# A change to a kernel

A Trainium2 kernel in raw Bass. Each change is traced through the code before it is run; then its result is given, and at the end why.

## The inputs

From the reference program:

~~~python
kernel_name = 'mk_lm_tower_d1_tok_ids768_r4_418d0b'
~~~

The reference program's inputs, by name, type and shape:

~~~text
x: int32 [16, 256]
L0_tok_basin_coords: float32 [32000, 64]
L0_tok_proj_w: float32 [192, 64]
L0_tok_norm_w: float32 [192]
L0_attn_Wq: float32 [192, 192]
L0_attn_bq: float32 [192]
L0_attn_Wk: float32 [192, 192]
L0_attn_bk: float32 [192]
L0_attn_Wv: float32 [192, 192]
L0_attn_bv: float32 [192]
L0_attn_Wc: float32 [192, 192]
L0_attn_bc: float32 [192]
L0_ffn_w_fc_sh: float32 [192, 192]
L0_ffn_w_proj_sh: float32 [192, 192]
L0_ffn_w1: float32 [8, 192, 192]
L0_ffn_w2: float32 [8, 192, 192]
L0_ffn_router_w: float32 [8, 192]
L0_ffn_balance_bias: float32 [8]
~~~

## The kernel

This version passes the check below. Parts that the changes do not touch are left out, as marked.

~~~python
import concourse.bass as bass
from concourse import mybir
from contextlib import ExitStack
P = 128
D = 192
KD = 64
DR = D - P
VOCAB = 32000
BATCH, SEQ = 16, 256
GT = 512
STEPS = BATCH * SEQ // GT
TR = GT // P
SG = GT // SEQ
QT = SEQ // P
NE = 8
HID = (NE + 1) * D
NCH = -(-HID // P)
ECH = NE * D // P
HP = NCH * P
LAG = 3
NU = 3
SCALE = float(D) ** -0.5
EPS_RMS, EPS_LN, EPS_TOP = 1e-8, 1e-5, 1e-20
BIG = 3.0e38
class Group:
    def __init__(self, i, off):
        self.n = 2 * i + off if off else 2 * i
        self.par = off % 2
        self.half = i + off // 2 if off // 2 else i
    def of(self, each, k):
        return self.n * each + k if k else self.n * each
def tower_kernel(nc, x, coords, w_proj, norm_w, w_qk, b_qk, w_v, b_v, w_c, b_c, w_up, w_down, w_router, b_bal, out):
    f32, f32r, i32 = mybir.dt.float32, mybir.dt.float32r, mybir.dt.int32
    ALU, ACT, AX = mybir.AluOpType, mybir.ActivationFunctionType, mybir.AxisListType
    ids_v = x.rearrange("b s -> (b s)").rearrange("(n p r) -> p n r", p=P, r=TR)
    out_v = out.rearrange("b s d -> (b s d)").rearrange("(n p f) -> n p f", p=P, f=TR * D)
    comb_dram = nc.dram_tensor("comb_scratch", (2, TR, NE, P), f32).ap()
    ctx = ExitStack()
    with ctx:
        def sb(name, shape, dt=f32):
            return ctx.enter_context(nc.sbuf_tensor(name, shape, dt))
        def sem(name):
            return ctx.enter_context(nc.semaphore(name))
        ident = sb("ident", [P, P])
# ... lines 45 to 56 left out
        BVC = sb("BVC", [P, 2 * D], f32r)
# ... lines 58 to 62 left out
        G = [sb(f"G{i}", [P, TR, KD]) for i in range(2)]
# ... lines 64 to 72 left out
        QB, KB = sb("QB", [P, 2, GT], f32r), sb("KB", [P, 2, GT], f32r)
# ... lines 74 to 87 left out
        h2 = [sb(f"h2{i}", [P, TR, D]) for i in range(2)]
        st2 = sb("st2", [P, TR, 6])
        mm2 = sb("mm2", [P, 6, TR])
        ve2 = sb("ve2", [P, TR])
        s2 = sb("s2", [P, TR])
        Z0h, Z0l, Z1 = [[sb(f"Z{s}_{i}", [P, GT], f32r) for i in range(2)] for s in ("0h", "0l", "1")]
        rt = sb("rt", [P, 14, TR, NE])
        rm = sb("rm", [P, 12, TR])
        combT = sb("combT", [P, P])
        combB = [sb(f"combB{i}", [P, ECH, GT]) for i in range(2)]
        OUT = [t[:, :, :].rearrange("p a b -> p (a b)")[:, 0:TR * D] for t in combB]
        R = [sb(f"R{i}", [P, GT]) for i in range(2)]
        U = [sb(f"U{i}", [P, GT]) for i in range(2)]
        Uh, Ul = [[sb(f"U{s}{i}", [P, GT], f32r) for i in range(NU)] for s in ("h", "l")]
# ... lines 102 to 104 left out
        def raw(base, n):
            at[0] += n
            assert at[0] <= ECH * GT
            return base[:, at[0] - n:at[0]]
# ... lines 109 to 117 left out
        def bank(name):
            return ctx.enter_context(nc.psum_tensor(name, [P, 512], f32))
        A = [bank("A0"), bank("A1")]
        B = [bank("B0"), bank("B1")]
        UB = [bank("U0p"), bank("U1p")]
        AC = [bank("acc0"), bank("acc1")]
        def two(t):
            return t[:, 0:2 * D].rearrange("p (a d) -> p a d", a=2)
        def halves(t):
            return t[:, 0:2 * P].rearrange("q (c p) -> q c p", c=2)
        def pair(t):
            return t[:, :].rearrange("q (c o p) -> q o c p", c=2, o=2)
        def pair_tok(t):
            return t[:, :].rearrange("q (p c o) -> q o c p", c=2, o=2)
# ... lines 132 to 150 left out
        s_xn = sem("normed")
# ... lines 152 to 163 left out
        s_ex = sem("exps_made")
# ... lines 165 to 175 left out
        s_p2 = sem("pool_second_scale_steps")
        s_xn2 = sem("second_normed")
# ... lines 178 to 181 left out
        s_lg = sem("logit_halves_added")
# ... lines 183 to 187 left out
        s_cs = sem("combine_copied")
        s_cd = sem("combine_stored")
        s_cb = [[sem(f"combine_spread{i}_{g}") for g in range(NE // 2)] for i in range(2)]
        s_up = sem("pe_up_made")
        s_r = sem("relu_made")
        s_t = sem("hidden_weighted")
        s_u = sem("hidden_squared")
        s_uh = sem("hidden_hi_made")
        s_ul = sem("hidden_lo_made")
        s_dn = sem("pe_down_made")
        s_ot = sem("output_made")
        s_out = sem("output_stored")
        NRC = 18
        GT_, E_, RMS_, BN_, XN_, XT_, QK_, V_, S_, EXP_, PT_ = 0, 1, 2, 3, 4, 5, (6, 7, 8), (9, 12), (9, 10), (10, 11), (11, 12)
        Y_, WC_, XN2_, ZT_, RT_, ROUTE_, ROOT_, CT_ = (0, 1), 2, 3, 4, 5, (5, 6, 7), 8, 9
        GATHER_ = (5, 7, 10, 12)
        block = ctx.enter_context(nc.Block())
        def schedule(eng, step):
            step(Group(0, 0), None, None, None)
            step(Group(0, 1), Group(0, 0), None, None)
            step(Group(0, 2), Group(0, 1), Group(0, 0), None)
            step(Group(0, 3), Group(0, 2), Group(0, 1), Group(0, 0))
            with eng.Fori(1, STEPS // 2 - 1) as i:
                step(Group(i, 2), Group(i, 1), Group(i, 0), Group(i, -1))
                step(Group(i, 3), Group(i, 2), Group(i, 1), Group(i, 0))
            last = STEPS // 2 - 1
            step(None, Group(last, 1), Group(last, 0), Group(last, -1))
            step(None, None, Group(last, 1), Group(last, 0))
            step(None, None, None, Group(last, 1))
        def chunk_at(k, lag, m, t):
            return (k - lag, m) if k >= lag else (k - lag + NCH, t)
        def downs_at(k, m, t):
            late = {0: (ECH - 1, ECH), 1: (ECH + 1,)}
            at = [(k - LAG, m)] if k >= LAG else [(j, t) for j in late.get(k, ())]
            return [(j, g) for j, g in at if g is not None]
        @block.sync
        def _(sp):
            sp.dma_start(ids[:, :, :], ids_v).then_inc(s_ids, 16)
            for half in (0, KD):
                sp.dma_start(rPJ[half:half + KD, :], w_proj).then_inc(s_raw[0], 16)
            sp.dma_start(normw[:, :], norm_w.partition_broadcast(P)).then_inc(s_raw[0], 16)
            sp.dma_start(rQK0, w_qk[0:P, :]).then_inc(s_raw[1], 16)
            for half in (0, KD):
                sp.dma_start(rQK1[half:half + DR, :], w_qk[P:D, :]).then_inc(s_raw[1], 16)
            sp.dma_start(bqk[:, :], b_qk).then_inc(s_raw[1], 16)
            sp.dma_start(rWV0, w_v[0:P, :]).then_inc(s_raw[2], 16)
            sp.dma_start(rRW0, w_router[0:P, :]).then_inc(s_raw[2], 16)
            for half in (0, KD):
                sp.dma_start(rWV1[half:half + DR, :], w_v[P:D, :]).then_inc(s_raw[2], 16)
                sp.dma_start(rRW1[half:half + DR, :], w_router[P:D, :]).then_inc(s_raw[2], 16)
            sp.dma_start(balb[:, :], b_bal.partition_broadcast(P)).then_inc(s_raw[2], 16)
            sp.wait_ge(s_zero, 2)
            sp.dma_start(rWC[:, 0:D], w_c[0:P, :]).then_inc(s_raw[2], 16)
            sp.dma_start(rWC[:, D:2 * D], w_c[KD:KD + P, :]).then_inc(s_raw[2], 16)
            sp.dma_start(rWC[0:KD, 2 * D:3 * D], w_c[P:D, :]).then_inc(s_raw[2], 16)
            sp.dma_start(rWC[KD:P, 3 * D:4 * D], w_c[0:KD, :]).then_inc(s_raw[2], 16)
            for row in (0, 32):
                sp.dma_start(rB[row:row + 1, 0:D], b_v.rearrange("(a n) -> a n", a=1)).then_inc(s_raw[2], 16)
                sp.dma_start(rB[row:row + 1, D:2 * D], b_c.rearrange("(a n) -> a n", a=1)).then_inc(s_raw[2], 16)
            sp.dma_start(rUP0, w_up[0:P, :]).then_inc(s_raw[3], 16)
            for half in (0, KD):
                sp.dma_start(rUP1[half:half + DR, :], w_up[P:D, :]).then_inc(s_raw[3], 16)
            sp.dma_start(rDN.rearrange("p (c n) -> p c n", c=NCH),
                         w_down.rearrange("(c p) n -> p c n", p=P)).then_inc(s_raw[3], 16)
            def step(a, b, m, t):
                if t is not None:
                    sp.wait_ge(s_ot, t.of(2, 2))
                    sp.dma_start(out_v[t.n, :, :], OUT[t.par]).then_inc(s_out, 16)
                if b is not None:
                    sp.wait_ge(s_cs, b.of(1, 1))
                    sp.dma_start(comb_dram[b.par].rearrange("r e p -> (r e) p"), combT[P - TR * NE:P, :]).then_inc(s_cd, 16)
                    sp.wait_ge(s_cd, b.of(16, 16))
                    if t is not None:
                        sp.wait_ge(s_out, t.of(16, 16))
                    for g in range(NE // 2):
                        for lo, hi, j, odd in ((0, P, 0, 0), (0, KD, 1, 0), (KD, P, 1, 1), (0, P, 2, 1)):
                            sp.dma_start(combB[b.par][lo:hi, 3 * g + j, :].rearrange("q (r p) -> q r p", r=TR),
                                         comb_dram[b.par, :, 2 * g + odd, :].partition_broadcast(hi - lo))\
                              .then_inc(s_cb[b.par][g], 16)
            schedule(sp, step)
            sp.wait_ge(s_out, 16 * STEPS)
        @block.gpsimd
        def _(pool):
            pool.memset(rWC, 0.0).then_inc(s_zero, 1)
            pool.memset(rB, 0.0).then_inc(s_zero, 1)
            pool.memset(ident[:, :], 0.0).then_inc(s_const, 1)
            pool.wait_ge(s_const, 1)
            pool.affine_select(out=ident[:, :], in_=ident[:, :], compare_op=ALU.not_equal, fill=1.0, base=0,
# ... lines 276 to 278 left out
            for e in range(NE):
                pool.memset(rank[:, :, e:e + 1], float(NE - e)).then_inc(s_const, 1)
            def gather(g, r):
                if r == 0:
                    pool.tensor_copy(row_now[g.par][:, :], rows[:, g.n, :]).then_inc(s_rowc, 1)
                    pool.wait_ge(s_rowc, g.of(1, 1))
                    if not (isinstance(g.n, int) and g.n < 2):
                        pool.wait_ge(s_gt, g.of(1, -1))
                pool.indirect_dma_start(out=G[g.par][:, r, :], out_offset=None, in_=coords,
                                        in_offset=bass.IndirectOffsetOnAxis(ap=row_now[g.par][:, r:r + 1], axis=0))\
                    .then_inc(s_gath[g.par], 16)
# ... lines 290 to 293 left out
            def step(a, b, m, t, following):
                for k in range(NCH):
                    if a is not None and k == RMS_:
                        pool.wait_ge(s_sq, a.of(2, 2))
                        pool.tensor_scalar(sA[:, 0, :], ss[:, :], 1.0 / D, EPS_RMS, ALU.mult, ALU.add).then_inc(s_ps, 1)
                        pool.wait_ge(s_ps, a.of(7, 1))
                        pool.tensor_tensor(sr1[a.par][:, :], sA[:, 0, :], nhalf[:, :], ALU.pow).then_inc(s_ps, 1)
                        pool.wait_ge(s_ps, a.of(7, 2))
                        pool.tensor_tensor(sA[:, 1, :], sr1[a.par][:, :], sr1[a.par][:, :], ALU.mult).then_inc(s_ps, 1)
                        pool.wait_ge(s_ps, a.of(7, 3))
                    if a is not None and k == XN_:
                        pool.wait_ge(s_mv, a.of(3, 3))
                        pool.tensor_tensor(sA[:, 2, :], sA[:, 1, :], mm[:, 5, :], ALU.mult).then_inc(s_ps, 1)
                        pool.wait_ge(s_ps, a.of(7, 4))
                        pool.tensor_scalar(sA[:, 3, :], sA[:, 2, :], 1.0 / D, EPS_LN, ALU.mult, ALU.add).then_inc(s_ps, 1)
                        pool.wait_ge(s_ps, a.of(7, 5))
                        pool.tensor_tensor(sA[:, 0, :], sA[:, 3, :], nhalf[:, :], ALU.pow).then_inc(s_ps, 1)
                        pool.wait_ge(s_ps, a.of(7, 6))
                        pool.tensor_tensor(sscl[:, :], sA[:, 0, :], sr1[a.par][:, :], ALU.mult).then_inc(s_ps, 1)
                    if b is not None and k == XN2_:
                        pool.wait_ge(s_mv2, b.of(3, 3))
                        pool.tensor_scalar(ve2[:, :], mm2[:, 5, :], 1.0 / D, EPS_LN, ALU.mult, ALU.add).then_inc(s_p2, 1)
                        pool.wait_ge(s_p2, b.of(2, 1))
                        pool.tensor_tensor(s2[:, :], ve2[:, :], nhalf[:, :], ALU.pow).then_inc(s_p2, 1)
                    if b is not None and k == ROOT_:
                        pool.wait_ge(s_comb, b.of(1, 1))
                        pool.tensor_tensor(rm[:, 10:12, :], rm[:, 8:10, :],
                                           phalf[:, 0:1].unsqueeze(2).to_broadcast([P, 2, TR]), ALU.pow).then_inc(s_root, 1)
                        pool.wait_ge(s_root, b.of(3, 1))
                        pool.tensor_tensor(rt[:, 11:13, :, :], rt[:, 6:11:4, :, :],
                                           rm[:, 10:12, :].unsqueeze(3).to_broadcast([P, 2, TR, NE]), ALU.mult).then_inc(s_root, 1)
                        pool.wait_ge(s_root, b.of(3, 2))
                        pool.tensor_tensor(rt[:, 13, :, :], rt[:, 11, :, :], rt[:, 12, :, :], ALU.add).then_inc(s_root, 1)
                    if m is not None and k < ECH:
                        if k % 3 == 0:
                            pool.wait_ge(s_cb[m.par][k // 3], m.half * 64 + 64)
                        pool.wait_ge(s_r, m.of(NCH, k + 1))
                        if t is not None or k >= 2:
                            pool.wait_ge(s_ul, m.of(NCH, k - 1))
                        pool.tensor_tensor(U[k % 2][:, :], R[k % 2][:, :], combB[m.par][:, k, :], ALU.mult)\
                            .then_inc(s_t, 1)
                    if following is not None and k in GATHER_:
                        gather(following, GATHER_.index(k))
# ... lines 337 to 349 left out
        def pieces(rawt, hi, lo, n, w=GT):
            return [(rawt[:, c:min(c + w, n)], hi[:, c:min(c + w, n)], lo[:, c:min(c + w, n)]) for c in range(0, n, w)]
# ... lines 352 to 354 left out
        qk_w = pieces(rQK0, QK0h, QK0l, 2 * D) + pieces(rQK1, QK1h, QK1l, 2 * D)
        rest_w = (pieces(rWV0, WV0h, WV0l, D) + pieces(rWV1, WV1h, WV1l, D) +
                  pieces(rWC, flatC[0], flatC[1], 4 * D, 4 * D) +
                  [(r, w[:, 0, :], w[:, 1, :]) for r, w in ((rRW0, RW0), (rRW1, RW1))])
        mlp_w = pieces(rUP0, UP0h, UP0l, HP) + pieces(rUP1, UP1h, UP1l, HP) + pieces(rDN, flatD[0], flatD[1], NCH * D)
        QK_LOADS, REST_LOADS, MLP_LOADS = 4, 15, 4
        QKW_, RESTW_, MLPW_ = 4, 6, 7
        N_PROJ = len(proj_w)
        N_QK = N_PROJ + len(qk_w)
        N_REST = N_QK + len(rest_w) + 1
        N_ALL = N_REST + len(mlp_w)
        def mlp_split_at(k):
            slots, n = NCH - MLPW_, k - MLPW_
            lo, hi = [x * len(mlp_w) // slots for x in (n, n + 1)]
            return [(N_REST + x, mlp_w[x]) for x in range(lo, hi)] if k >= MLPW_ else []
        @block.scalar
        def _(act):
            act.preload_act_table(ACT.Exp)
            act.wait_ge(s_raw[0], 48)
            for src, hi, lo in proj_w:
                act.activation(hi, src, ACT.Copy).then_inc(s_whi, 1)
            def split(k):
                if k == QKW_:
                    act.wait_ge(s_raw[1], 16 * QK_LOADS)
                    for src, hi, lo in qk_w:
                        act.activation(hi, src, ACT.Copy).then_inc(s_whi, 1)
                if k == RESTW_:
                    act.wait_ge(s_raw[2], 16 * REST_LOADS)
                    for src, hi, lo in rest_w:
                        act.activation(hi, src, ACT.Copy).then_inc(s_whi, 1)
                    act.activation(BVC[:, :], rB, ACT.Copy).then_inc(s_whi, 1)
                if k == MLPW_:
                    act.wait_ge(s_raw[3], 16 * MLP_LOADS)
                for n, (src, hi, lo) in mlp_split_at(k):
                    act.activation(hi, src, ACT.Copy).then_inc(s_whi, 1)
            def step(a, b, m, t):
                for k in range(NCH):
                    if a is not None and b is None:
                        split(k)
                    j, g = chunk_at(k, 1, m, t)
                    if g is not None:
                        if j < ECH:
                            act.wait_ge(s_t, g.of(ECH, j + 1))
                            act.activation(U[j % 2][:, :], U[j % 2][:, :], ACT.Square).then_inc(s_u, 1)
                        else:
                            act.wait_ge(s_r, g.of(NCH, j + 1))
                            act.wait_ge(s_ul, g.of(NCH, j - 1))
                            act.activation(U[j % 2][:, :], R[j % 2][:, :], ACT.Square).then_inc(s_u, 1)
                    if a is not None:
                        if k == GT_:
                            act.wait_ge(s_gt, a.of(1, 1))
                            for o in range(2):
                                last = act.activation(pair(GTs)[0:KD, o], halves(A[0])[o * KD:(o + 1) * KD], ACT.Copy)
                            last.then_inc(s_gth, 1)
# ... lines 409 to 415 left out
                        if k == XT_:
                            act.wait_ge(s_xt, a.of(2, 1))
                            act.activation(X0h[:, :].rearrange("q (p r) -> q p r", r=TR),
                                           A[1][:, :].rearrange("q (r p) -> q p r", r=TR), ACT.Copy).then_inc(s_xh, 1)
                            act.wait_ge(s_xt, a.of(2, 2))
                            for o in range(2):
# ... lines 422 to 435 left out
                        for c in range(2):
                            if k == V_[c]:
                                act.wait_ge(s_v, a.of(2, c + 1))
                                act.activation(Vh[:, 2 * c:2 * c + 2, :], two(A[c]), ACT.Copy).then_inc(s_vh, 1)
                            if k == EXP_[c]:
                                act.wait_ge(s_nb, a.of(2, c + 1))
                                for q in range(QT):
                                    last = act.activation(Pr[:, c, q, :], B[c][:, q * SEQ:(q + 1) * SEQ], ACT.Exp,
                                                          bias=nb[:, c, q:q + 1], scale=SCALE,
                                                          accum_out=rs[:, c, q:q + 1])
                                last.then_inc(s_ex, 1)
                            if k == PT_[c]:
                                act.wait_ge(s_pt, a.of(2, c + 1))
                                act.activation(PTh[:, c, :, :], B[c][:, :].rearrange("p (t q) -> p t q", t=QT), ACT.Copy)\
                                   .then_inc(s_pth, 1)
                    if b is not None:
# ... lines 452 to 454 left out
                                act.wait_ge(s_ri, b.of(2, c + 1))
                                for q in range(QT):
                                    last = act.activation(Yh[:, q, :, c, :],
                                                          two(B[c])[:, q, :].rearrange("p (a c) -> p c a", c=3),
                                                          ACT.Identity, scale=ri[:, c, q:q + 1])
                                last.then_inc(s_yh, 1)
                        if k == ZT_:
                            act.wait_ge(s_zt, b.of(2, 1))
                            act.activation(Z0h[b.par][:, :], B[0][:, :], ACT.Copy).then_inc(s_zh, 1)
                            act.wait_ge(s_zt, b.of(2, 2))
                            for o in range(2):
                                last = act.activation(pair(Z1[b.par])[0:DR, o], halves(B[1])[o * DR:(o + 1) * DR], ACT.Copy)
                            last.then_inc(s_zh, 1)
                        if k == RT_:
                            act.wait_ge(s_lg, b.of(1, 1))
                            act.activation(rt[:, 0, :, :], rt[:, 13, :, :], ACT.Exp, scale=-1.0).then_inc(s_re, 1)
                        if k == CT_:
                            act.wait_ge(s_ct, b.of(1, 1))
                            if not (isinstance(b.n, int) and b.n == 0):
                                act.wait_ge(s_cd, b.of(16, 0))
                            act.activation(combT[P - TR * NE:P, :], B[1][P - TR * NE:P, 0:P], ACT.Copy).then_inc(s_cs, 1)
                    if g is not None:
                        act.wait_ge(s_u, g.of(NCH, j + 1))
                        if j >= NU:
                            act.wait_ge(s_dn, g.of(NCH, j - NU + 1))
                        elif not (isinstance(g.n, int) and g.n == 0):
                            act.wait_ge(s_dn, g.of(NCH, (-1, 0, -2)[j]))
                        act.activation(Uh[j % NU][:, :], U[j % 2][:, :], ACT.Copy).then_inc(s_uh, 1)
                    if m is not None:
                        act.wait_ge(s_up, m.of(NCH, k + 1))
                        if t is not None or k >= 2:
                            act.wait_ge(s_u, m.of(NCH, k - 1))
                        act.activation(R[k % 2][:, :], UB[k % 2][:, :], ACT.Relu).then_inc(s_r, 1)
            schedule(act, step)
        @block.vector
        def _(dve):
            dve.memset(ones[:, :].bitcast(f32), 1.0).then_inc(s_ones, 1)
            dve.memset(K1l[KD:P, :].bitcast(f32), 0.0).then_inc(s_ones, 1)
            dve.wait_ge(s_ids, 16)
# ... lines 494 to 502 left out
            def lows(made, pieces):
                for n, (src, hi, lo) in enumerate(pieces):
                    dve.wait_ge(s_whi, made + n + 1)
                    dve.tensor_tensor(lo, src, hi.bitcast(f32), ALU.subtract).then_inc(s_wlo, 1)
            lows(0, proj_w)
            def split(k):
                if k == QKW_:
                    lows(N_PROJ, qk_w)
                if k == RESTW_:
                    lows(N_QK, rest_w)
                    dve.wait_ge(s_whi, N_REST)
                    dve.tensor_tensor(BVC[32:33, :], rB[32:33, :], BVC[32:33, :].bitcast(f32), ALU.subtract).then_inc(s_wlo, 1)
                for n, piece in mlp_split_at(k):
                    lows(n, [piece])
            def step(a, b, m, t):
                for k in range(NCH):
                    if a is not None and b is None:
                        split(k)
                    if t is not None and k == WC_:
                        dve.wait_ge(s_dn, t.of(NCH, NCH))
                        for c in range(2):
                            dve.tensor_tensor(OUT[t.par][:, 2 * c * D:(2 * c + 2) * D].rearrange("p (r d) -> p r d", r=2), two(AC[c]),
                                              h2[t.par][:, 2 * c:2 * c + 2, :], ALU.add).then_inc(s_ot, 1)
                    if a is not None:
                        if k == GT_:
# ... lines 528 to 537 left out
                        if k == XT_:
                            dve.wait_ge(s_xh, a.of(2, 1))
                            dve.tensor_tensor(X0l[:, :].rearrange("q (p r) -> q p r", r=TR),
                                              A[1][:, :].rearrange("q (r p) -> q p r", r=TR),
                                              X0h[:, :].bitcast(f32).rearrange("q (p r) -> q p r", r=TR),
                                              ALU.subtract).then_inc(s_xl, 1)
                            dve.wait_ge(s_xh, a.of(2, 2))
                            for o in range(2):
# ... lines 546 to 562 left out
                        for c in range(2):
                            if k == V_[c]:
                                dve.wait_ge(s_vh, a.of(2, c + 1))
                                dve.tensor_tensor(Vl[:, 2 * c:2 * c + 2, :], two(A[c]),
                                                  Vh[:, 2 * c:2 * c + 2, :].bitcast(f32), ALU.subtract).then_inc(s_vl, 1)
                            if k == PT_[c]:
                                dve.wait_ge(s_pth, a.of(2, c + 1))
                                dve.tensor_tensor(PTl[:, c, :, :], B[c][:, :].rearrange("p (t q) -> p t q", t=QT),
                                                  PTh[:, c, :, :].bitcast(f32), ALU.subtract).then_inc(s_ptl, 1)
                    if b is not None:
                        for c in range(2):
# ... lines 574 to 589 left out
                                last.then_inc(s_h2, 1)
                                dve.wait_ge(s_h2, b.of(2, c + 1))
                                for r in (2 * c, 2 * c + 1):
                                    last = dve.bn_stats(st2[:, r, :], h2[b.par][:, r, :])
                            last.then_inc(s_st2, 1)
                            moments(b, st2, mm2, s_st2, s_mv2)
                        if k == RT_:
                            dve.wait_ge(s_rt, b.of(1, 1))
                            dve.tensor_reduce(rt[:, 13, :, :], B[0][:, 0:2 * TR * NE].rearrange("p (r a e) -> p r e a", r=TR, a=2),
                                              AX.X, ALU.add).then_inc(s_lg, 1)
                        if k == ZT_:
                            dve.wait_ge(s_zh, b.of(2, 1))
                            dve.tensor_tensor(Z0l[b.par][:, :], B[0][:, :], Z0h[b.par][:, :].bitcast(f32), ALU.subtract)\
                               .then_inc(s_zl, 1)
                            dve.wait_ge(s_zh, b.of(2, 2))
                            for o in range(2):
                                last = dve.tensor_tensor(pair(Z1[b.par])[DR:P, o], halves(B[1])[o * DR:(o + 1) * DR],
                                                         pair(Z1[b.par])[0:DR, o].bitcast(f32), ALU.subtract)
                            last.then_inc(s_zl, 1)
                    if b is not None:
                        if k == XN2_:
                            dve.wait_ge(s_p2, b.of(2, 2))
                            normed(h2[b.par], mm2[:, 3, :], s2).then_inc(s_xn2, 1)
                    j, g = chunk_at(k, 1, m, t)
                    if g is not None:
                        dve.wait_ge(s_uh, g.of(NCH, j + 1))
                        dve.tensor_tensor(Ul[j % NU][:, :], U[j % 2][:, :], Uh[j % NU][:, :].bitcast(f32), ALU.subtract)\
                           .then_inc(s_ul, 1)
                    if b is not None:
                        if k in ROUTE_:
                            route(b, ROUTE_.index(k))
                    if a is not None:
                        if k == BN_:
                            dve.wait_ge(s_fw, a.of(2, 2))
                            for r in range(TR):
# ... lines 625 to 627 left out
                        if k == XN_:
                            dve.wait_ge(s_ps, a.of(7, 7))
                            normed(Fw[a.par], mm[:, 3, :], sscl).then_inc(s_xn, 1)
                        for c in range(2):
                            if k == S_[c]:
# ... lines 633 to 637 left out
                            if k == EXP_[c]:
                                dve.wait_ge(s_ex, a.of(2, c + 1))
                                dve.reciprocal(ri[:, c, :], rs[:, c, :]).then_inc(s_ri, 1)
            def normed(src, mean, scale):
                for r in range(TR):
                    c, odd = r // 2, r % 2
                    for lo, hi, at in (((0, P, 2 * P), (P, D, D)) if odd else ((0, D, 0),)):
                        last = dve.tensor_scalar(xn[:, c, at:at + hi - lo], src[:, r, lo:hi], mean[:, r:r + 1],
                                                 scale[:, r:r + 1], ALU.subtract, ALU.mult)
                return last
            def moments(g, stats, to, s_in, s_to):
                dve.wait_ge(s_in, g.of(1, 1))
                dve.tensor_tensor(to[:, 0, :], stats[:, :, 1], stats[:, :, 4], ALU.add)
                dve.tensor_tensor(to[:, 1, :], stats[:, :, 1], stats[:, :, 4], ALU.subtract)
                dve.tensor_tensor(to[:, 2, :], stats[:, :, 2], stats[:, :, 5], ALU.add).then_inc(s_to, 1)
                dve.wait_ge(s_to, g.of(3, 1))
                dve.tensor_scalar(to[:, 3, :], to[:, 0, :], 0.5, None, ALU.mult)
                dve.tensor_tensor(to[:, 4, :], to[:, 1, :], to[:, 1, :], ALU.mult).then_inc(s_to, 1)
                dve.wait_ge(s_to, g.of(3, 2))
                dve.scalar_tensor_tensor(to[:, 5, :], to[:, 4, :], D / 4.0, to[:, 2, :], ALU.mult, ALU.add).then_inc(s_to, 1)
            def route(b, part):
                c = (0, 6, 12)[part]
                def link(ins):
                    nonlocal c
                    c += 1
                    ins.then_inc(s_rc, 1)
                    dve.wait_ge(s_rc, b.of(NRC, c))
                def wide(i):
                    return rm[:, i, :].unsqueeze(2).to_broadcast([P, TR, NE])
                def largest(one, sel):
                    link(dve.tensor_reduce(rm[:, 2 * one, :], rt[:, sel, :, :], AX.X, ALU.max))
                    link(dve.tensor_tensor(rt[:, 4 + 4 * one, :, :], rt[:, sel, :, :], wide(2 * one), ALU.is_equal))
                if part == 0:
                    dve.wait_ge(s_re, b.of(1, 1))
                    link(dve.tensor_scalar(rt[:, 1, :, :], rt[:, 0, :, :], 1.0, None, ALU.add))
                    link(dve.reciprocal(rt[:, 2, :, :], rt[:, 1, :, :]))
                    link(dve.tensor_tensor(rt[:, 3, :, :], rt[:, 2, :, :],
                                           balb[:, :].unsqueeze(1).to_broadcast([P, TR, NE]), ALU.add))
                    largest(0, 3)
                    link(dve.tensor_tensor(rt[:, 5, :, :], rt[:, 4, :, :], rank[:, :, :], ALU.mult))
                    assert c == 6, c
                if part == 1:
                    link(dve.tensor_reduce(rm[:, 1, :], rt[:, 5, :, :], AX.X, ALU.max))
                    link(dve.tensor_tensor(rt[:, 6, :, :], rt[:, 5, :, :], wide(1), ALU.is_equal))
                    link(dve.scalar_tensor_tensor(rt[:, 7, :, :], rt[:, 6, :, :], -BIG, rt[:, 3, :, :], ALU.mult, ALU.add))
                    largest(1, 7)
                    link(dve.tensor_tensor(rt[:, 9, :, :], rt[:, 8, :, :], rank[:, :, :], ALU.mult))
                    assert c == 12, c
                if part == 2:
                    link(dve.tensor_reduce(rm[:, 3, :], rt[:, 9, :, :], AX.X, ALU.max))
                    link(dve.tensor_tensor(rt[:, 10, :, :], rt[:, 9, :, :], wide(3), ALU.is_equal))
                    link(dve.tensor_tensor(rt[:, 11:13, :, :], rt[:, 6:11:4, :, :],
                                           rt[:, 2, :, :].unsqueeze(1).to_broadcast([P, 2, TR, NE]), ALU.mult))
                    link(dve.tensor_reduce(rm[:, 4:6, :], rt[:, 11:13, :, :], AX.X, ALU.add))
                    link(dve.scalar_tensor_tensor(rm[:, 6, :], rm[:, 4, :], EPS_TOP, rm[:, 5, :], ALU.add, ALU.add))
                    link(dve.reciprocal(rm[:, 7, :], rm[:, 6, :]))
                    dve.tensor_tensor(rm[:, 8:10, :], rm[:, 4:6, :],
                                      rm[:, 7, :].unsqueeze(1).to_broadcast([P, 2, TR]), ALU.mult).then_inc(s_comb, 1)
                    assert c == NRC, c
            schedule(dve, step)
        @block.tensor
        def _(pe):
            pe.wait_ge(s_const, 12)
            pe.wait_ge(s_ones, 2)
            def split5(dst, s0h, s0l, s1, mvh, mvl, m1h, m1l, start, stop, tail=None):
                pe.matmul(dst, s0h, mvh, start=start, stop=False, skip_group_check=True)
                pe.matmul(dst, s0h, mvl, start=False, stop=False, skip_group_check=True)
                pe.matmul(dst, s0l, mvh, start=False, stop=False, skip_group_check=True)
                pe.matmul(dst, s1, m1h, start=False, stop=False, skip_group_check=True)
                last = pe.matmul(dst, s1, m1l, start=False, stop=stop and tail is None, skip_group_check=True)
                if tail is not None:
                    last = pe.matmul(dst, tail[0], tail[1], start=False, stop=stop, skip_group_check=True)
                return last
            def weights5(dst, w0h, w0l, w1h, w1l, xh, xl, x1):
                pe.matmul(dst, w0h, xh, start=True, stop=False)
                pe.matmul(dst, w0h, xl, start=False, stop=False)
                pe.matmul(dst, w0l, xh, start=False, stop=False)
                pe.matmul(dst, w1h, x1, start=False, stop=False)
                return pe.matmul(dst, w1l, x1, start=False, stop=True)
            def stage_a(a, k):
# ... lines 718 to 765 left out
                        last = split5(two(A[c])[:, r, :], X0h[:, tok], X0l[:, tok], X1[:, tok], WV0h[:, :], WV0l[:, :],
                                      WV1h[:, :], WV1l[:, :], True, True, tail=(ones[:, :], BVC[:, 0:D]))
                    last.then_inc(s_v, 1)
                if k in S_:
                    c = S_.index(k)
                    pe.wait_ge(s_qkl, a.of(3, 3))
                    if later:
                        pe.wait_ge(s_lg if c == 0 else s_cs, a.of(1, 0))
                    for q in range(QT):
                        qs = slice(c * SEQ + q * P, c * SEQ + (q + 1) * P)
                        ks = slice(c * SEQ, (c + 1) * SEQ)
                        last = split5(B[c][:, q * SEQ:(q + 1) * SEQ], Q0h[:, qs], Q0l[:, qs], Q1[:, qs], K0h[:, ks],
                                      K0l[:, ks], K1h[:, ks], K1l[:, ks], True, True)
                    last.then_inc(s_s, 1)
                if k in PT_:
                    c = PT_.index(k)
                    pe.wait_ge(s_ex, a.of(2, c + 1))
                    for q in range(QT):
                        for kt in range(QT):
                            last = pe.transpose(B[c][:, kt * SEQ + q * P:kt * SEQ + (q + 1) * P],
                                                Pr[:, c, q, kt * P:(kt + 1) * P], ident[:, :])
                    last.then_inc(s_pt, 1)
            WC_UNITS = [[(0, 0, 0), (1, 0, 2)], [(1, 0, 3), (0, 1, 1)], [(1, 1, 0), (0, 2, 2)], [(0, 2, 3), (1, 2, 1)]]
            def stage_b(b, k):
                if k in Y_:
                    c = Y_.index(k)
                    pe.wait_ge(s_ptl, b.of(2, c + 1))
                    pe.wait_ge(s_vl, b.of(2, 2))
                    for q in range(QT):
                        dst = two(B[c])[:, q, :]
                        for kt in range(QT):
                            qs, v = slice(q * P, (q + 1) * P), c * QT + kt
                            pe.matmul(dst, PTh[:, c, kt, qs], Vh[:, v, :], start=kt == 0, stop=False, skip_group_check=True)
                            pe.matmul(dst, PTh[:, c, kt, qs], Vl[:, v, :], start=False, stop=False, skip_group_check=True)
                            last = pe.matmul(dst, PTl[:, c, kt, qs], Vh[:, v, :], start=False, stop=kt == QT - 1,
                                             skip_group_check=True)
                    last.then_inc(s_y, 1)
                if k == WC_:
                    pe.wait_ge(s_yl, b.of(2, 2))
                    for c in range(2):
                        for r in range(2):
                            dst = two(B[c])[:, r, :]
                            for n, (qt, e3, w) in enumerate(WC_UNITS[2 * c + r]):
                                yh = Yh[:, qt, e3, :, :].rearrange("p s a -> p (s a)")
                                yl = Yl[:, qt, e3, :, :].rearrange("p s a -> p (s a)")
                                pe.matmul(dst, yh, WCh[:, w, :], start=n == 0, stop=False, skip_group_check=True)
                                pe.matmul(dst, yh, WCl[:, w, :], start=False, stop=False, skip_group_check=True)
                                pe.matmul(dst, yl, WCh[:, w, :], start=False, stop=False, skip_group_check=True)
                            last = pe.matmul(dst, ones[:, :], BVC[:, D:2 * D], start=False, stop=True, skip_group_check=True)
                        last.then_inc(s_wc, 1)
                if k == ZT_:
                    pe.wait_ge(s_xn2, b.of(1, 1))
                    for r in range(TR):
                        last = pe.transpose(B[0][:, r * P:(r + 1) * P], xn[:, r // 2, r % 2 * 2 * P:r % 2 * 2 * P + P], ident[:, :])
                    last.then_inc(s_zt, 1)
                    for c in range(2):
                        last = pe.transpose(B[1][:, c * P:(c + 1) * P], xn[:, c, P:2 * P], ident[:, :])
                    last.then_inc(s_zt, 1)
                if k == RT_:
                    pe.wait_ge(s_zl, b.of(2, 2))
                    z0h, z0l, z1 = Z0h[b.par], Z0l[b.par], Z1[b.par]
                    for r in range(TR):
                        tok = slice(r * P, (r + 1) * P)
                        dst = B[0][:, 2 * r * NE:2 * (r + 1) * NE]
                        w0, w1 = [w[:, :, :].rearrange("p a e -> p (a e)") for w in (RW0, RW1)]
                        pe.matmul(dst, z0h[:, tok], w0, start=True, stop=False, skip_group_check=True)
                        pe.matmul(dst, z0l[:, tok], w0, start=False, stop=False, skip_group_check=True)
                        last = pe.matmul(dst, z1[:, tok], w1, start=False, stop=True, skip_group_check=True)
                    last.then_inc(s_rt, 1)
                if k == CT_:
                    pe.wait_ge(s_root, b.of(3, 3))
                    pe.transpose(B[1][:, 0:P], rt[:, 10:14, :, :].rearrange("p i r e -> p (i r e)"), ident[:, :])\
                      .then_inc(s_ct, 1)
            def step(a, b, m, t):
                for k in range(NCH):
                    late_b = k in (ZT_, CT_)
                    if b is not None and not late_b:
                        stage_b(b, k)
                    if a is not None:
                        stage_a(a, k)
                    if m is not None:
                        if k == 0:
                            pe.wait_ge(s_zl, m.of(2, 2))
                            if t is None:
                                pe.wait_ge(s_wlo, N_ALL)
                        if t is not None or k >= 2:
                            pe.wait_ge(s_r, m.of(NCH, k - 1))
                        cols = slice(k * P, (k + 1) * P)
                        weights5(UB[k % 2][:, :], UP0h[:, cols], UP0l[:, cols], UP1h[:, cols], UP1l[:, cols],
                                 Z0h[m.par][:, :], Z0l[m.par][:, :], Z1[m.par][:, :]).then_inc(s_up, 1)
                    if b is not None and late_b:
                        stage_b(b, k)
                    for j, g in downs_at(k, m, t):
                        pe.wait_ge(s_ul, g.of(NCH, j + 1))
                        if j == 0 and t is not None:
                            pe.wait_ge(s_ot, g.of(2, 0))
                        for c in range(TR):
                            dst = two(AC[c // 2])[:, c % 2, :]
                            tok = slice(c * P, (c + 1) * P)
                            for n, (u, w) in enumerate(((Uh, DNh), (Uh, DNl), (Ul, DNh))):
                                last = pe.matmul(dst, u[j % NU][:, tok], w[:, j, :], start=j == 0 and n == 0 and c % 2 == 0,
                                                 stop=j == NCH - 1 and n == 2, skip_group_check=True)
                        last.then_inc(s_dn, 1)
            schedule(pe, step)
_IN = ["x", "coords", "w_proj", "norm_w", "w_qk", "b_qk", "w_v", "b_v", "w_c", "b_c", "w_up", "w_down", "w_router", "b_bal"]
def kernel(**inputs):
# ... lines 872 to 889 left out
    for name in _IN:
        v = np.ascontiguousarray(laid[name])
        arrays[f"in_{name}"] = v
        args.append(nc.dram_tensor(f"in_{name}", v.shape, mybir.dt.from_np(v.dtype), kind="ExternalInput").ap())
    args.append(nc.dram_tensor("out_y", (BATCH, SEQ, D), mybir.dt.float32, kind="ExternalOutput").ap())
# ... lines 895 to 898 left out
~~~

## The check

Each version is built for the chip and then run in the instruction-level simulator with its race detector on. The run must end, and the outputs must be finite and agree with the reference within bounds. A version can fail by a data race, a semaphore race, a deadlock, NaN or inf, wrong values, a read of memory that it has not written, or a refusal by the build. The simulator fills memory that was never written with NaN and refuses most reads of bytes that still belong to an earlier tile. The race detector takes semaphore waits and drains, with what follows from them, as order. Queue order serves between TensorE's matmuls and transposes, except in the row-tile case below; on another engine it does not order a compute instruction's write after an earlier compute instruction's read, whatever the distance. It also counts as data races, when nothing orders them, two engines on one PSUM bank and 32-partition quadrant, reads included; two matmuls from different row tiles of one tiling mode into one bank and quadrant; and two Pool instructions in which different Q7 cores both read or both write the same 16 partitions, the cores being counted from each operand's start partition. A wait on an engine's compute instruction covers its earlier compute instructions. Most reads of SBUF or PSUM bytes last written under another tensor's name are refused, padding included.

## Change 1, to the kernel above

~~~diff
--- before.py
+++ after.py
@@ -198,9 +198,10 @@
         s_ot = sem("output_made")
         s_out = sem("output_stored")
         NRC = 18
-        GT_, E_, RMS_, BN_, XN_, XT_, QK_, V_, S_, EXP_, PT_ = 0, 1, 2, 3, 4, 5, (6, 7, 8), (9, 12), (9, 10), (10, 11), (11, 12)
-        Y_, WC_, XN2_, ZT_, RT_, ROUTE_, ROOT_, CT_ = (0, 1), 2, 3, 4, 5, (5, 6, 7), 8, 9
-        GATHER_ = (5, 7, 10, 12)
+        GT_, E_, BN_, RMS_, LN_, XN_, XT_, QK_, S_, EXP_, V_, PT_ = 0, 1, 2, 2, 3, 3, 4, (5, 6, 7), (8, 9), (9, 10), (8, 11), (11, 12)
+        Y_, WC_, LN2_, XN2_, ZT_, RT_, ROUTE_, ROOT_, CT_ = (0, 1), 3, 4, 4, 5, 6, (7, 8, 9), 10, 10
+        OUT_ = 2
+        GATHER_ = (5, 7, 9, 12)
         block = ctx.enter_context(nc.Block())
         def schedule(eng, step):
             step(Group(0, 0), None, None, None)
@@ -301,7 +302,7 @@
                         pool.wait_ge(s_ps, a.of(7, 2))
                         pool.tensor_tensor(sA[:, 1, :], sr1[a.par][:, :], sr1[a.par][:, :], ALU.mult).then_inc(s_ps, 1)
                         pool.wait_ge(s_ps, a.of(7, 3))
-                    if a is not None and k == XN_:
+                    if a is not None and k == LN_:
                         pool.wait_ge(s_mv, a.of(3, 3))
                         pool.tensor_tensor(sA[:, 2, :], sA[:, 1, :], mm[:, 5, :], ALU.mult).then_inc(s_ps, 1)
                         pool.wait_ge(s_ps, a.of(7, 4))
@@ -310,7 +311,7 @@
                         pool.tensor_tensor(sA[:, 0, :], sA[:, 3, :], nhalf[:, :], ALU.pow).then_inc(s_ps, 1)
                         pool.wait_ge(s_ps, a.of(7, 6))
                         pool.tensor_tensor(sscl[:, :], sA[:, 0, :], sr1[a.par][:, :], ALU.mult).then_inc(s_ps, 1)
-                    if b is not None and k == XN2_:
+                    if b is not None and k == LN2_:
                         pool.wait_ge(s_mv2, b.of(3, 3))
                         pool.tensor_scalar(ve2[:, :], mm2[:, 5, :], 1.0 / D, EPS_LN, ALU.mult, ALU.add).then_inc(s_p2, 1)
                         pool.wait_ge(s_p2, b.of(2, 1))
@@ -358,7 +359,7 @@
                   [(r, w[:, 0, :], w[:, 1, :]) for r, w in ((rRW0, RW0), (rRW1, RW1))])
         mlp_w = pieces(rUP0, UP0h, UP0l, HP) + pieces(rUP1, UP1h, UP1l, HP) + pieces(rDN, flatD[0], flatD[1], NCH * D)
         QK_LOADS, REST_LOADS, MLP_LOADS = 4, 15, 4
-        QKW_, RESTW_, MLPW_ = 4, 6, 7
+        QKW_, RESTW_, MLPW_ = 3, 6, 7
         N_PROJ = len(proj_w)
         N_QK = N_PROJ + len(qk_w)
         N_REST = N_QK + len(rest_w) + 1
@@ -392,14 +393,6 @@
                     if a is not None and b is None:
                         split(k)
                     j, g = chunk_at(k, 1, m, t)
-                    if g is not None:
-                        if j < ECH:
-                            act.wait_ge(s_t, g.of(ECH, j + 1))
-                            act.activation(U[j % 2][:, :], U[j % 2][:, :], ACT.Square).then_inc(s_u, 1)
-                        else:
-                            act.wait_ge(s_r, g.of(NCH, j + 1))
-                            act.wait_ge(s_ul, g.of(NCH, j - 1))
-                            act.activation(U[j % 2][:, :], R[j % 2][:, :], ACT.Square).then_inc(s_u, 1)
                     if a is not None:
                         if k == GT_:
                             act.wait_ge(s_gt, a.of(1, 1))
@@ -458,6 +451,27 @@
                                                           two(B[c])[:, q, :].rearrange("p (a c) -> p c a", c=3),
                                                           ACT.Identity, scale=ri[:, c, q:q + 1])
                                 last.then_inc(s_yh, 1)
+                    if g is not None:
+                        if j < ECH:
+                            act.wait_ge(s_t, g.of(ECH, j + 1))
+                            act.activation(U[j % 2][:, :], U[j % 2][:, :], ACT.Square).then_inc(s_u, 1)
+                        else:
+                            act.wait_ge(s_r, g.of(NCH, j + 1))
+                            act.wait_ge(s_ul, g.of(NCH, j - 1))
+                            act.activation(U[j % 2][:, :], R[j % 2][:, :], ACT.Square).then_inc(s_u, 1)
+                    if m is not None:
+                        act.wait_ge(s_up, m.of(NCH, k + 1))
+                        if t is not None or k >= 2:
+                            act.wait_ge(s_u, m.of(NCH, k - 1))
+                        act.activation(R[k % 2][:, :], UB[k % 2][:, :], ACT.Relu).then_inc(s_r, 1)
+                    if g is not None:
+                        act.wait_ge(s_u, g.of(NCH, j + 1))
+                        if j >= NU:
+                            act.wait_ge(s_dn, g.of(NCH, j - NU + 1))
+                        elif not (isinstance(g.n, int) and g.n == 0):
+                            act.wait_ge(s_dn, g.of(NCH, (-1, 0, -2)[j]))
+                        act.activation(Uh[j % NU][:, :], U[j % 2][:, :], ACT.Copy).then_inc(s_uh, 1)
+                    if b is not None:
                         if k == ZT_:
                             act.wait_ge(s_zt, b.of(2, 1))
                             act.activation(Z0h[b.par][:, :], B[0][:, :], ACT.Copy).then_inc(s_zh, 1)
@@ -472,19 +486,7 @@
                             act.wait_ge(s_ct, b.of(1, 1))
                             if not (isinstance(b.n, int) and b.n == 0):
                                 act.wait_ge(s_cd, b.of(16, 0))
-                            act.activation(combT[P - TR * NE:P, :], B[1][P - TR * NE:P, 0:P], ACT.Copy).then_inc(s_cs, 1)
-                    if g is not None:
-                        act.wait_ge(s_u, g.of(NCH, j + 1))
-                        if j >= NU:
-                            act.wait_ge(s_dn, g.of(NCH, j - NU + 1))
-                        elif not (isinstance(g.n, int) and g.n == 0):
-                            act.wait_ge(s_dn, g.of(NCH, (-1, 0, -2)[j]))
-                        act.activation(Uh[j % NU][:, :], U[j % 2][:, :], ACT.Copy).then_inc(s_uh, 1)
-                    if m is not None:
-                        act.wait_ge(s_up, m.of(NCH, k + 1))
-                        if t is not None or k >= 2:
-                            act.wait_ge(s_u, m.of(NCH, k - 1))
-                        act.activation(R[k % 2][:, :], UB[k % 2][:, :], ACT.Relu).then_inc(s_r, 1)
+                            act.activation(combT[P - TR * NE:P, :], B[0][P - TR * NE:P, 0:P], ACT.Copy).then_inc(s_cs, 1)
             schedule(act, step)
         @block.vector
         def _(dve):
@@ -518,7 +520,7 @@
                 for k in range(NCH):
                     if a is not None and b is None:
                         split(k)
-                    if t is not None and k == WC_:
+                    if t is not None and k == OUT_:
                         dve.wait_ge(s_dn, t.of(NCH, NCH))
                         for c in range(2):
                             dve.tensor_tensor(OUT[t.par][:, 2 * c * D:(2 * c + 2) * D].rearrange("p (r d) -> p r d", r=2), two(AC[c]),
@@ -593,6 +595,16 @@
                                     last = dve.bn_stats(st2[:, r, :], h2[b.par][:, r, :])
                             last.then_inc(s_st2, 1)
                             moments(b, st2, mm2, s_st2, s_mv2)
+                    if b is not None:
+                        if k == XN2_:
+                            dve.wait_ge(s_p2, b.of(2, 2))
+                            normed(h2[b.par], mm2[:, 3, :], s2).then_inc(s_xn2, 1)
+                    j, g = chunk_at(k, 1, m, t)
+                    if g is not None:
+                        dve.wait_ge(s_uh, g.of(NCH, j + 1))
+                        dve.tensor_tensor(Ul[j % NU][:, :], U[j % 2][:, :], Uh[j % NU][:, :].bitcast(f32), ALU.subtract)\
+                           .then_inc(s_ul, 1)
+                    if b is not None:
                         if k == RT_:
                             dve.wait_ge(s_rt, b.of(1, 1))
                             dve.tensor_reduce(rt[:, 13, :, :], B[0][:, 0:2 * TR * NE].rearrange("p (r a e) -> p r e a", r=TR, a=2),
@@ -606,16 +618,6 @@
                                 last = dve.tensor_tensor(pair(Z1[b.par])[DR:P, o], halves(B[1])[o * DR:(o + 1) * DR],
                                                          pair(Z1[b.par])[0:DR, o].bitcast(f32), ALU.subtract)
                             last.then_inc(s_zl, 1)
-                    if b is not None:
-                        if k == XN2_:
-                            dve.wait_ge(s_p2, b.of(2, 2))
-                            normed(h2[b.par], mm2[:, 3, :], s2).then_inc(s_xn2, 1)
-                    j, g = chunk_at(k, 1, m, t)
-                    if g is not None:
-                        dve.wait_ge(s_uh, g.of(NCH, j + 1))
-                        dve.tensor_tensor(Ul[j % NU][:, :], U[j % 2][:, :], Uh[j % NU][:, :].bitcast(f32), ALU.subtract)\
-                           .then_inc(s_ul, 1)
-                    if b is not None:
                         if k in ROUTE_:
                             route(b, ROUTE_.index(k))
                     if a is not None:
@@ -769,8 +771,8 @@
                 if k in S_:
                     c = S_.index(k)
                     pe.wait_ge(s_qkl, a.of(3, 3))
-                    if later:
-                        pe.wait_ge(s_lg if c == 0 else s_cs, a.of(1, 0))
+                    if c == 0 and later:
+                        pe.wait_ge(s_lg, a.of(1, 0))
                     for q in range(QT):
                         qs = slice(c * SEQ + q * P, c * SEQ + (q + 1) * P)
                         ks = slice(c * SEQ, (c + 1) * SEQ)
@@ -780,13 +782,15 @@
                 if k in PT_:
                     c = PT_.index(k)
                     pe.wait_ge(s_ex, a.of(2, c + 1))
+                    if c == 0 and later:
+                        pe.wait_ge(s_cs, a.of(1, 0))
                     for q in range(QT):
                         for kt in range(QT):
                             last = pe.transpose(B[c][:, kt * SEQ + q * P:kt * SEQ + (q + 1) * P],
                                                 Pr[:, c, q, kt * P:(kt + 1) * P], ident[:, :])
                     last.then_inc(s_pt, 1)
             WC_UNITS = [[(0, 0, 0), (1, 0, 2)], [(1, 0, 3), (0, 1, 1)], [(1, 1, 0), (0, 2, 2)], [(0, 2, 3), (1, 2, 1)]]
-            def stage_b(b, k):
+            def stage_b(b, k, a):
                 if k in Y_:
                     c = Y_.index(k)
                     pe.wait_ge(s_ptl, b.of(2, c + 1))
@@ -834,13 +838,15 @@
                     last.then_inc(s_rt, 1)
                 if k == CT_:
                     pe.wait_ge(s_root, b.of(3, 3))
-                    pe.transpose(B[1][:, 0:P], rt[:, 10:14, :, :].rearrange("p i r e -> p (i r e)"), ident[:, :])\
+                    if a is not None:
+                        pe.wait_ge(s_ex, a.of(2, 1))
+                    pe.transpose(B[0][:, 0:P], rt[:, 10:14, :, :].rearrange("p i r e -> p (i r e)"), ident[:, :])\
                       .then_inc(s_ct, 1)
             def step(a, b, m, t):
                 for k in range(NCH):
                     late_b = k in (ZT_, CT_)
                     if b is not None and not late_b:
-                        stage_b(b, k)
+                        stage_b(b, k, a)
                     if a is not None:
                         stage_a(a, k)
                     if m is not None:
@@ -854,7 +860,7 @@
                         weights5(UB[k % 2][:, :], UP0h[:, cols], UP0l[:, cols], UP1h[:, cols], UP1l[:, cols],
                                  Z0h[m.par][:, :], Z0l[m.par][:, :], Z1[m.par][:, :]).then_inc(s_up, 1)
                     if b is not None and late_b:
-                        stage_b(b, k)
+                        stage_b(b, k, a)
                     for j, g in downs_at(k, m, t):
                         pe.wait_ge(s_ul, g.of(NCH, j + 1))
                         if j == 0 and t is not None:
~~~

### Trace

1. Hunks in order.
   - Slot constants: BN 3→2, LN split off at 3, XN 3, XT 4, QK 5-7, S 8/9, EXP 9/10, V 8/11, PT 11/12, WC 3, LN2/XN2 4, ZT 5, RT 6, ROUTE 7-9, ROOT and CT 10, OUT 2, gathers 5/7/9/12.
   - Pool: `XN_`→`LN_` (sA, s_ps), `XN2_`→`LN2_` (ve2, s2, s_p2). QKW_ 4→3.
   - ACT: square, Relu and Uh copy now stand after the a part and the Y part, with Relu before Uh; ZT, RT and CT come last; CT reads B[0].
   - DVE: output add at OUT_; XN2 and Ul come before RT and ZT.
   - PE: S for c=1 drops s_cs, PT for c=0 gains it; CT goes to B[0] after s_ex.

2. NCH = 14 and ECH = 12, so k runs 0..13. HID = 1728 gives 13.5 chunks, rounded up to 14.

3. xn is shared by group a and group b. DVE writes it for a at k=3, and PE transposes it at k=4. Can DVE's XN2 write at k=4 overtake the transposes? In the DVE body the `k == XT_` part comes first and does `dve.wait_ge(s_xh, a.of(2, 2))`. ACT raises that after `s_xt, a.of(2, 2)`, hence after the transposes. XN2 follows in the same k. Next, ZT reads xn at k=5. The next step's XN writes at k=3, long after DVE waited `s_zh, b.of(2, 2)`. Both directions close.

4. Pool/DVE chain. DVE BN runs at the end of k=2 and gives s_mv. Pool LN at k=3 waits on it after its k=2 product, which needs s_r 3 (ACT Relu k=2) and s_ul 1 (DVE k=1). DVE XN at the end of k=3 waits s_ps 7. Before it stand WC (s_wc, PE k=3) and Ul j=2 (ACT k=3), neither of which needs XN. LN2 at Pool k=4 waits s_mv2 from DVE k=3. DVE XN2 at k=4 waits s_p2 2, issued by Pool before its k=4 product. No cycle.

5. ACT order and chunk buffers.
   - Relu k writes R[k%2] and waits `s_u, m.of(NCH, k - 1)`, i.e. square k-2, which followed Pool's read through s_t, or itself read R for j of 12 and 13.
   - At k=1 with t present the value is 14n, the square of t's chunk 13. That is issued at ACT k=0, in front, so it closes.
   - Relu k waits s_up k+1. PE k issues stage_b(k) and stage_a(k) first; do these need ACT instructions that come later in the same k? RT at k=6 needs s_zl from DVE k=5, which needs ACT's k=5 tail. That tail needs PE's k=5 ZT, issued after up 5. All are a slot earlier.
   - Y at k=0 needs s_ptl from k=11, and Y at k=1 needs k=12.
   - S1 at k=9 needs only s_qkl, from k=7.

6. Uh before its old content is consumed? For j=3 the wait is s_dn 14n+1, chunk 0, issued on PE at k=3 and met by ACT at k=4. For j=0 it is 14n-1 (chunk 12, PE k=0), for j=1 14n (chunk 13, PE k=1, needing Ul 13 from DVE k=0), for j=2 14n-2 (chunk 11). The slots 0, 1, 2 match 12%3, 13%3, 11%3. Good.

7. DVE and ACT at ZT and RT. At k=5 DVE does Ul j=4 (s_uh, ACT k=5, issued before ZT on ACT) and then waits s_zh. At k=6 DVE does Ul j=5, then RT, giving s_lg, while ACT has already issued Uh and waits s_lg at its tail. The two orders agree.

8. B[0] history in a middle trip: Y k0, WC k3, ZT k5, RT k6, S0 k8, CT k10, PT0 k11. WC follows s_yl. ZT waits s_xn2, after h2 took WC's result. RT waits s_zl. S0 waits `s_lg, a.of(1, 0)`. CT waits `s_ex, a.of(2, 1)`. Exp c=0 itself waited s_nb, so DVE's look at B[0] is covered too. PT0 waits `s_cs, a.of(1, 0)` = a.n, the copies of groups up to b. The bank rule of one engine per bank and quadrant holds by these waits.

9. B[1]: S1 at k=9 lost its s_cs wait. Was it needed? CT no longer touches B[1]. The last readers are ACT and DVE at ZT, and PE waited `s_zl, b.of(2, 2)` at RT in k=6. PT1 waits s_ex 2. Closed.

10. Deadlock around CT. PE at k=10 waits s_root 3 and s_ex. Pool ROOT at k=10 waits s_comb from ROUTE part 2 on DVE k=9. That needs s_re (ACT k=6) and Ul j=8 (ACT k=9). Exp 0 on ACT k=9 needs s_nb from DVE k=8. ACT's exp 1 at k=10 needs s_nb 2 from DVE k=9, where the c=0 branch first waits s_ex 1, issued at ACT k=9. ACT's CT wait on s_ct comes after its Relu and Uh, so PE's up 10 is drained. PE k=11 waits s_cs from ACT k=10. No cycle.

11. Tail steps. With a None, CT skips the s_ex wait. B[0] was last read by DVE at RT, and s_root follows s_comb, behind that read. The first step has no b. The second has b=0 and `later` (its definition is left out) for a=1. In `Group(i, ...)` steps the counts are affine, so the same values apply.

12. Same-partition transposed copy: `B[0][P - TR * NE:P, 0:P]` is partitions 96..127, rt index 13, as before, with 4*4*8 = 128 columns.

13. Output add at k=2 reads h2[t.par], and h2[b.par] (same parity) is rewritten at k=3 instead of within k=2. What orders the write after the read on DVE? The deciding lines (574-589) are left out. The diff removes no wait there; with a present, the BN part at k=2 probably adds own-semaphore waits between, but its tail (625-627) is not shown. AC is read at k=2 after s_dn. PE's down 0 at k=3 waits `s_ot, g.of(2, 0)`, so AC closes.

14. First-step weights. QKW_ = 3 precedes QK at 5. RESTW_ = 6 precedes V at 8. MLP pieces at 7..13 precede m=0's `s_wlo, N_ALL`. The order of pieces on ACT and DVE is unchanged, so the s_whi numbers still match.

15. A banks: XT 4, QK 5-7 and V0 8 keep their old order, one slot earlier. V1 moves to k=11 with PT0, after V0. The waits of QK and V are in left-out parts of stage_a; no printed line contradicts them. PT0 and V1 at k=11 use B[0] and A[1], and ACT and DVE both serve c=0's PT first. PE issues V1 first and then PT0, and neither needs the other's consumer.

16. Gathers at 5/7/9/12 come after RMS at k=2, so `row_now` is rewritten only once s_sq of group a has been seen. rt[:, 13] is rewritten by DVE at k=6 of the next step, behind PT0's s_cs chain from the transposed read.

17. Nothing printed fails. The riskiest new access is CT's write into B[0] between exp and PT0, closed by `pe.wait_ge(s_ex, a.of(2, 1))` and `pe.wait_ge(s_cs, a.of(1, 0))`. The remaining doubt lies in the left-out waits of stage_a and the h2 write. The forecast is a pass.

Verdict before the run: it passes the check (chance of passing: 82 in 100).

### Result

The version passed the check.

## Why change 1 passed

A near version deadlocked:

~~~text
DeadlockException: Deadlock detected!
simulate(): machine quiescent with 17 timeline(s) still parked — deadlock:
  core 0 I-100: parked on SemWait { wait: SyncWait { sync_type: semaphore, id: 160, ant_name: Some("combine_copied"), wait_mode: sem_ge_imm, wait_value: Some(2), wait_reg: None }, receive_overhead_ns: 0 }
  core 0 I-1118: parked on SemWait { wait: SyncWait { sync_type: semaphore, id: 154, ant_name: Some("logit_halves_added"), wait_mode: sem_ge_imm, wait_value: Some(2), wait_reg: None }, receive_overhead_ns: 8 }
[cut]
~~~

From that version to this one:

~~~diff
--- before.py
+++ after.py
@@ -465,4 +465,11 @@
                             act.wait_ge(s_u, m.of(NCH, k - 1))
                         act.activation(R[k % 2][:, :], UB[k % 2][:, :], ACT.Relu).then_inc(s_r, 1)
+                    if g is not None:
+                        act.wait_ge(s_u, g.of(NCH, j + 1))
+                        if j >= NU:
+                            act.wait_ge(s_dn, g.of(NCH, j - NU + 1))
+                        elif not (isinstance(g.n, int) and g.n == 0):
+                            act.wait_ge(s_dn, g.of(NCH, (-1, 0, -2)[j]))
+                        act.activation(Uh[j % NU][:, :], U[j % 2][:, :], ACT.Copy).then_inc(s_uh, 1)
                     if b is not None:
                         if k == ZT_:
@@ -481,11 +488,4 @@
                                 act.wait_ge(s_cd, b.of(16, 0))
                             act.activation(combT[P - TR * NE:P, :], B[0][P - TR * NE:P, 0:P], ACT.Copy).then_inc(s_cs, 1)
-                    if g is not None:
-                        act.wait_ge(s_u, g.of(NCH, j + 1))
-                        if j >= NU:
-                            act.wait_ge(s_dn, g.of(NCH, j - NU + 1))
-                        elif not (isinstance(g.n, int) and g.n == 0):
-                            act.wait_ge(s_dn, g.of(NCH, (-1, 0, -2)[j]))
-                        act.activation(Uh[j % NU][:, :], U[j % 2][:, :], ACT.Copy).then_inc(s_uh, 1)
             schedule(act, step)
         @block.vector
~~~

The easiest place to break was the change's reordering on ACT and DVE at `k == RT_` (6). DVE now issues Ul for chunk 5 after `dve.wait_ge(s_uh, g.of(NCH, j + 1))`, ahead of the `tensor_reduce` that increments `s_lg`. ACT must therefore issue its chunk-5 `Uh` copy before `act.wait_ge(s_lg, b.of(1, 1))`, and in this version it does.

The near version had the same DVE order, but its `Uh` copy stood after the RT and CT tail. ACT waited for `s_lg` with the copy still behind it, while DVE waited for `s_uh` with the reduce behind it. The message fits: I-1118 is parked on `logit_halves_added` for 2, which is `b.of(1, 1)` with `b.n` = 1. That is `step(Group(0, 2), Group(0, 1), Group(0, 0), None)`, the first step holding both b and m; in the step before, g is None and the value 1 is reached. I-100 on `combine_copied` for 2 is likely SP's `sp.wait_ge(s_cs, b.of(1, 1))`, a follower.

In the kernel before the change both engines put the RT work first, so the orders agreed. The deciding rule comes from the code: each engine takes its waits in program order, and the two orders must not cross. The message fits it, though its printed part does not show DVE's wait on `s_uh`.

On a chip. No chip run of this version is shown, and a pass in the simulator leaves that open.

The trace in hindsight. The forecast was right. Step 7 decided it: "ACT has already issued Uh and waits s_lg at its tail", against DVE's Ul for j=5 and then RT. Step 17 ranks CT's write into B[0] as the riskiest access; the near run shows the closest break was the pair in step 7. Step 13 rested on left-out lines and a guess ("probably"): the write of `h2` after the output add is not printed. The pass settles that doubt for the simulator, as it does the unseen `stage_a` waits in step 15.

To carry over. When work is reordered inside two engines' loop bodies, list at each slot the waits each engine takes before the increment the other needs, and check that they do not cross, starting with the first step in which both groups are present.
